# A change to a kernel

A Trainium2 kernel in raw Bass. Each change is traced through the code before it is run; then its result is given, and at the end why.

## The inputs

From the reference program:

~~~python
kernel_name = 'mk_flamingo_gated_d1_seqx_r4_157ac0'
~~~

The reference program's inputs, by name, type and shape:

~~~text
x: float32 [32, 128, 512]
ctx_2048: float32 [32, 128, 512]
g_xattn: float32 [1]
g_ffn: float32 [1]
L0_xattn_Wq: float32 [512, 512]
L0_xattn_bq: float32 [512]
L0_xattn_Wk: float32 [512, 512]
L0_xattn_bk: float32 [512]
L0_xattn_Wv: float32 [512, 512]
L0_xattn_bv: float32 [512]
L0_xattn_Wo: float32 [512, 512]
L0_xattn_bo: float32 [512]
L0_ffn_weight: float32 [512, 512]
L0_ffn_bias: float32 [512]
L0_ffn_x_tensor_scale: float32 []
~~~

## The kernel

This version passes the check below. Parts that the changes do not touch are left out, as marked.

~~~python
from contextlib import ExitStack
import concourse.bass as bass
from concourse import mybir
F32 = mybir.dt.float32
F32R = mybir.dt.float32r
BF16 = mybir.dt.bfloat16
I32 = mybir.dt.int32
ALU = mybir.AluOpType
ACT = mybir.ActivationFunctionType
AX_X = mybir.AxisListType.X
UNROLL = 4
EPS = 1e-5
EXPONENT = 0x7F800000
F8_MAX, F4_MAX = 448.0, 6.0
MASKED = -1e30
class Tile:
    def __init__(self, n, k):
        self.n, self.k = n, k
    def __sub__(self, d):
        return Tile(self.n, self.k - d)
    def __add__(self, d):
        return Tile(self.n, self.k + d)
    def done(self, each=1, ring=1):
        at = (self.k // ring + 1) * each
        return at if self.n is None else self.n * (UNROLL // ring * each) + at
    def link(self, each, j):
        return self.done(each) - (each - j)
    def index(self):
        return self.k if self.n is None else self.n * UNROLL + self.k
def build(nc, x, ctx_in, g_xattn, g_ffn, Wq, bq, Wk, bk, Wv, bv, Wo, bo, Wf, bf, x_scale, out):
    NT, P, D = x.shape
    H, HD = 16, 32
    KC = D // P
    QD = 32
    NQ = P // QD
    NPI = 4
    PAIR = 2 * H
    BLK = 16
    NB = D // BLK
    LAST = NT + 2
    LOOP0 = 6
    LOOPS = (NT - 2 - LOOP0) // UNROLL
    LOOP1 = LOOP0 + UNROLL * LOOPS
    LN, QS = 5, 8
    T0 = Tile(None, 0)
    def valid(t):
        return t.n is not None or 0 <= t.k < NT
    def wait(eng, sem, t, each=1, ring=1):
        if valid(t):
            eng.wait_ge(sem, t.done(each, ring))
    with ExitStack() as stack:
        def sb(name, shape, dt=F32):
            return stack.enter_context(nc.sbuf_tensor(name, shape, dt))
        def sem(name):
            return stack.enter_context(nc.semaphore(name))
        ident = sb("ident", [P, P])
        ident16 = sb("ident16", [P, P], BF16)
        onesR = sb("onesR", [P, P], F32R)
        maskA = sb("maskA", [P, P], BF16)
        maskB = sb("maskB", [P, D], BF16)
        WTh = [sb(f"WTh_{w}", [P, KC, D], F32R) for w in "qkvo"]
        WTl = [sb(f"WTl_{w}", [P, KC, D], F32R) for w in "qkvo"]
        WfT = sb("WfT", [P, KC, D], BF16)
        bias = [sb(f"bias_{w}", [P, D], F32R) for w in "qk"]
        bvB = sb("bvB", [P, D])
        gbo = sb("gbo", [P, D])
        gbf = sb("gbf", [P, D])
        braw = sb("braw", [P, 2, D])
        half = sb("half", [P, 1])
        g2 = sb("g2", [P, 2])
        tg = sb("tg", [P, 2])
# ... lines 72 to 79 left out
        xTh, xTl = sb("xTh", [P, D], F32R), sb("xTl", [P, D], F32R)
        cTh, cTl = sb("cTh", [P, D], F32R), sb("cTl", [P, D], F32R)
        QA = sb("QA", [P, 2, D])
        KA = sb("KA", [P, D])
        KBD = sb("KBD", [P, NQ, D])
        vN = sb("vN", [P, 2, D])
        v_dram = nc.dram_tensor("v_scratch", [2, P, D], F32, kind="Internal").ap()
        VV = sb("VV", [P, 2, D])
        sx = sb("sx", [P, D])
        pe_ = sb("probs", [P, D])
        pn = sb("probs_n", [P, D])
        PT = sb("PT", [P, D])
        PBD = sb("PBD", [P, NQ, D])
        oN = sb("oN", [P, D])
        oTh, oTl = sb("oTh", [P, D], F32R), sb("oTl", [P, D], F32R)
        x1 = sb("x1", [P, D])
        x1b = sb("x1b", [P, 2, D])
        xh2 = sb("xh2", [P, D])
        yq = sb("yq", [P, D])
# ... lines 99 to 107 left out
        ssum = sb("ssum", [P, H])
        srec = sb("srec", [P, H])
        ln1 = sb("ln1", [P, 16])
        ln2 = sb("ln2", [P, 16])
        blk = sb("blk", [P, 8, NB])
        bhi = [oTh, oTl]
        wraw = [sb("wraw0", [P, KC, D]), sb("wraw1", [P, KC, D]), KBD, PBD]
        wraw.append(wraw[0])
        wblk = braw[:, :, :].rearrange("p a (i b) -> p (a i) b", b=KC * NB)
        wf = wraw[4][:, :, :].rearrange("p a k -> p (a k)")
        wy = wraw[1][:, :, :].rearrange("p a k -> p (a k)")
        wdq = wf.bitcast(BF16)[:, 0:KC * D]
        def wb(i):
            return wblk[:, i, :]
        banks = [stack.enter_context(nc.psum_tensor(f"bank{b}", [P, D], F32)) for b in range(8)]
        b_Wo, b_cT, b_Q, b_K, b_V, b_S, b_PV, b_oT = banks
        b_xT, b_F = b_oT, b_K
        WF_BANK = [b_K, b_Wo]
        b_dT = b_cT[:, 0:D // 2].bitcast(BF16)
        W_BANK = [0, 1, 2, 3, 4, 5, 6, 0, 5, 6, 0, 5, 0, 6, 0, 6]
        def bank_free(m):
            return max([n + 1 for n in range(m) if W_BANK[n] == W_BANK[m]], default=0)
        x_in = [sem("x_in0"), sem("x_in1")]
        c_in = [sem("c_in0"), sem("c_in1")]
        v_out = [sem("v_out0"), sem("v_out1")]
        v_in = [sem("v_in0"), sem("v_in1")]
        stored = [sem("stored0"), sem("stored1")]
        small_in, bqk_in, gbo_in, bv_in, gbf_in = sem("small_in"), sem("bqk_in"), sem("gbo_in"), sem("bv_in"), sem("gbf_in")
        w_in, wz = [sem(f"w_in{i}") for i in range(5)], sem("wz")
        set_pool, set_dve, set_act, set_pe = sem("set_pool"), sem("set_dve"), sem("set_act"), sem("set_pe")
        set_hi, set_lo, wq_dve, wq_pool = sem("set_hi"), sem("set_lo"), sem("wq_dve"), sem("wq_pool")
        set_wf, kbd_zero, pbd_zero = sem("set_wf"), sem("kbd_zero"), sem("pbd_zero")
        ln1_dve, ln1_ag, ln1_pow, xhat_ok, xb_ok = sem("ln1_dve"), sem("ln1_ag"), sem("ln1_pow"), sem("xhat_ok"), sem("xb_ok")
        xT_mm, xT_hi, xT_lo = sem("xT_mm"), sem("xT_hi"), sem("xT_lo")
        cT_mm, cT_hi, cT_lo = sem("cT_mm"), sem("cT_hi"), sem("cT_lo")
        Q_mm, K_mm, V_mm = sem("Q_mm"), sem("K_mm"), sem("V_mm")
        QA_ok, KA_ok, KBD_ok, vN_ok, vraw_ok = sem("QA_ok"), sem("KA_ok"), sem("KBD_ok"), sem("vN_ok"), sem("vraw_ok")
        S_mm, max_ok, sx_ok, exp_ok = sem("S_mm"), sem("max_ok"), sem("sx_ok"), sem("exp_ok")
        sum_ok, rec_ok, pn_ok, PT_ok, PBD_ok = sem("sum_ok"), sem("rec_ok"), sem("pn_ok"), sem("PT_ok"), sem("PBD_ok")
        PV_mm, oN_ok, oT_mm, oT_hi, oT_lo = sem("PV_mm"), sem("oN_ok"), sem("oT_mm"), sem("oT_hi"), sem("oT_lo")
        Wo_mm, x1_ok, x1b_ok = sem("Wo_mm"), sem("x1_ok"), sem("x1b_ok")
        ln2_ag, ln2_std = sem("ln2_ag"), sem("ln2_std")
        ln2_dve, ln2_pow, xh2_ok, blk_ok = sem("ln2_dve"), sem("ln2_pow"), sem("xh2_ok"), sem("blk_ok")
        y_ok, ex_ok, cq_ok, sq_ok, rq_ok = sem("y_ok"), sem("ex_ok"), sem("cq_ok"), sem("sq_ok"), sem("rq_ok")
        xdq_ok, dT_mm, xdT_ok, F_mm = sem("xdq_ok"), sem("dT_mm"), sem("xdT_ok"), sem("F_mm")
        fs_ok, out_ok = sem("fs_ok"), sem("out_ok")
        def blocks(ap):
            return ap.rearrange("p (b k) -> p b k", k=BLK)
        def per_block(ap, nb=NB):
            return ap.unsqueeze(2).to_broadcast([P, nb, BLK])
        def groups(ap):
            return ap.rearrange("p (b g) -> p b g", g=PAIR)
        def per_group(ap):
            return ap.unsqueeze(2).to_broadcast([P, H, PAIR])
        def by_head(ap):
            return ap.rearrange("p (h d) -> p h d", d=HD)
        def by_token(ap):
            return ap.rearrange("p (v h) -> p h v", h=H)
        def steps(eng, step, setup=()):
            for s in range(LOOP0):
                step(Tile(None, s))
                if s < len(setup):
                    setup[s]()
            with eng.Fori(0, LOOPS) as n:
                for u in range(UNROLL):
                    step(Tile(n, LOOP0 + u))
            for s in range(LOOP1, LAST + 1):
                step(Tile(None, s))
        block = stack.enter_context(nc.Block())
        @block.sync
        def _(sp):
            def load_w(i, w):
                sp.dma_start(wraw[i][:, :, :], w.rearrange("(a p) k -> p a k", p=P)).then_inc(w_in[i], 16)
            def dram_row(t):
                return t.index() if t.n is None else sp.snap(t.index())
            def load_x(t):
                src = x[dram_row(t), :, :]
                wait(sp, xhat_ok, t - 2)
                wait(sp, xb_ok, t - 2)
                sp.dma_start(xin[:, t.k % 2, :], src).then_inc(x_in[t.k % 2], 16)
            def load_c(t):
                src = ctx_in[dram_row(t), :, :]
                wait(sp, cT_mm, t - 2)
                sp.dma_start(cin[:, t.k % 2, :], src).then_inc(c_in[t.k % 2], 16)
            def load_rows(dst, src, signal):
                sp.dma_start(dst[:, :], src.unsqueeze(0).to_broadcast([P, D])).then_inc(signal, 16)
            load_x(T0)
            load_w(0, Wq)
            load_c(T0)
            load_w(1, Wk)
            load_w(2, Wv)
            load_rows(gbo, bo, gbo_in)
            load_x(T0 + 1)
            load_rows(bvB, bv, bv_in)
            load_c(T0 + 1)
            load_w(3, Wo)
            load_rows(gbf, bf, gbf_in)
            sp.wait_ge(set_pe, KC)
            load_w(4, Wf)
            def step(s):
                if valid(s + 2):
                    load_x(s + 2)
                if valid(s):
                    wait(sp, PV_mm, s - 2)
                if valid(s + 2):
                    load_c(s + 2)
                t = s
                if valid(t):
                    slot = t.k % 2
                    wait(sp, v_in[slot], t - 2, 16, 2)
                    sp.wait_ge(vN_ok, t.done())
                    sp.dma_start(v_dram[slot], vN[:, slot, :]).then_inc(v_out[slot], 16)
                    sp.wait_ge(v_out[slot], t.done(16, 2))
                    sp.dma_start(VV[:, slot, :].rearrange("p (q d) -> p q d", d=HD),
                                 v_dram[slot].rearrange("(q m) (g d) -> (m g) q d", m=2 * NQ, g=H))\
                        .then_inc(v_in[slot], 16)
                t = s - 3
                if valid(t):
                    dst = out[dram_row(t), :, :]
                    sp.wait_ge(out_ok, t.done())
                    sp.dma_start(dst, obuf[:, t.k % 2, :]).then_inc(stored[t.k % 2], 16)
            steps(sp, step)
            for slot in range(2):
                sp.wait_ge(stored[slot], 16 * (NT // 2))
        @block.gpsimd
        def _(pool):
# ... lines 234 to 239 left out
            pool.tensor_copy(ident16[:, :], ident[:, :]).then_inc(set_pool, 1)
            def first_rsqrt(t, stats, chain, signal):
                pool.wait_ge(chain, t.link(LN, 2))
                pool.tensor_tensor(stats[:, 9:10], stats[:, 8:9], half[:, :], ALU.pow).then_inc(signal, 1)
            def residual(t):
                wait(pool, x1_ok, t - 4)
                if t.n is None and t.k == 0:
                    pool.wait_ge(set_dve, 4)
                pool.tensor_tensor(xb[:, t.k % 4, :], xin[:, t.k % 2, :], gbo[:, :], ALU.add).then_inc(xb_ok, 1)
            def wait_normalise(t):
                pool.wait_ge(ln1_dve, t.done(LN))
                wait(pool, xT_mm, t - 2)
            def normalise(t):
                pool.tensor_scalar(xhat[:, t.k % 2, :], xin[:, t.k % 2, :], ln1[:, 11:12], ln1[:, 12:13],
                                   ALU.add, ALU.mult).then_inc(xhat_ok, 1)
            def step(s):
                t = s + 1
# ... lines 257 to 261 left out
                if valid(t):
                    pool.wait_ge(sq_ok, t.done())
                    wait(pool, xdq_ok, t - 1)
                    pool.tensor_tensor(rq[:, :], sq[:, :], cq[:, :], ALU.subtract).then_inc(rq_ok, 1)
                t = s + 1
                if valid(t):
                    normalise(t)
                if s.n is None and s.k == 0:
                    pool.wait_ge(set_pe, 3 * KC)
                    pool.memset(KBD[:, :, :], 0.0).then_inc(kbd_zero, 1)
                if s.n is None and s.k == 1:
                    pool.wait_ge(wq_dve, 3)
# ... lines 274 to 276 left out
                if valid(t):
                    pool.wait_ge(rec_ok, t.done())
                    wait(pool, PT_ok, t - 1)
                    pool.tensor_tensor(groups(pn[:, :]), groups(pe_[:, :]), per_group(srec[:, :]),
                                       ALU.mult).then_inc(pn_ok, 1)
                t = s - 2
                if valid(t):
                    first_rsqrt(t, ln2, ln2_dve, ln2_pow)
                    wait(pool, out_ok, t - 2)
                    if t.n is None and t.k == 0:
                        pool.wait_ge(set_dve, 5)
                    pool.tensor_tensor(x1b[:, t.k % 2, :], x1[:, :], gbf[:, :], ALU.add).then_inc(x1b_ok, 1)
                t = s
                if valid(t):
                    pool.wait_ge(vraw_ok, t.done())
                    if t.n is None and t.k == 0:
                        pool.wait_ge(bv_in, 16)
                    pool.tensor_tensor(vN[:, t.k % 2, :], vN[:, t.k % 2, :], bvB[:, :], ALU.add).then_inc(vN_ok, 1)
                t = s - 3
                if valid(t):
                    pool.wait_ge(fs_ok, t.done())
                    wait(pool, stored[t.k % 2], t - 2, 16, 2)
                    pool.tensor_tensor(obuf[:, t.k % 2, :], fs[:, :], x1b[:, t.k % 2, :], ALU.add)\
                        .then_inc(out_ok, 1)
                t = s - 2
                if valid(t):
                    pool.wait_ge(blk_ok, t.done(QS))
                    wait(pool, sq_ok, t - 1)
                    pool.tensor_tensor(blocks(yq[:, :]), blocks(xh2[:, :]), per_block(blk[:, 7, :]),
                                       ALU.mult).then_inc(y_ok, 1)
            def behind_step0():
                pool.wait_ge(set_pe, 4 * KC)
                pool.memset(PBD[:, :, :], 0.0).then_inc(pbd_zero, 1)
                pool.wait_ge(wq_dve, 2)
                pool.partition_all_reduce(wst[:, 1:2], wst[:, 0:1], P, bass.bass_isa.ReduceOp.max)\
                    .then_inc(wq_pool, 1)
# ... lines 313 to 316 left out
            steps(pool, step, [behind_step0])
        @block.scalar
        def _(act):
            for b, src in enumerate((bq, bk)):
                act.dma_start(braw[0:QD + 1:QD, b, :], src.unsqueeze(0).to_broadcast([2, D])).then_inc(bqk_in, 16)
            for dst, src in ((g2[:, 0:1], g_xattn), (g2[:, 1:2], g_ffn)):
                act.dma_start(dst, src.unsqueeze(0).to_broadcast([P, 1])).then_inc(small_in, 16)
            act.dma_start(ts[:, :], x_scale.to_broadcast([P, 1])).then_inc(small_in, 16)
            def high(i):
                for k in range(KC):
                    m = KC * i + k
                    act.wait_ge(set_pe, m + 1)
                    act.activation(WTh[i][:, k, :], banks[W_BANK[m]][:, :], ACT.Copy).then_inc(set_hi, 1)
            def high_x(t):
                act.wait_ge(xT_mm, t.done())
                wait(act, Q_mm, t - 1)
                act.activation(xTh[:, :], b_xT[:, :], ACT.Copy).then_inc(xT_hi, 1)
            def high_ctx(t):
                act.wait_ge(cT_mm, t.done())
                wait(act, V_mm, t - 1)
                act.activation(cTh[:, :], b_cT[:, :], ACT.Copy).then_inc(cT_hi, 1)
            def weight_f():
                for part, bank in enumerate(WF_BANK):
                    act.wait_ge(set_pe, 4 * KC + part + 1)
                    act.activation(WfT[:, 2 * part:2 * part + 2, :].rearrange("p a n -> p (a n)"),
                                   bank[:, :].bitcast(BF16), ACT.Copy).then_inc(set_wf, 1)
            def step(s):
                t = s - 2
                if valid(t):
                    act.wait_ge(oT_mm, t.done())
                    wait(act, Wo_mm, t - 1)
                    act.activation(oTh[:, :], b_oT[:, :], ACT.Copy).then_inc(oT_hi, 1)
                t = s - 1
                if valid(t):
                    act.wait_ge(sx_ok, t.done())
                    wait(act, pn_ok, t - 1)
                    act.activation(pe_[:, :], sx[:, :], ACT.Exp).then_inc(exp_ok, 1)
                t = s
                if valid(t):
                    act.wait_ge(KA_ok, t.done())
                    wait(act, S_mm, t - 1)
                    if t.n is None and t.k == 0:
                        act.wait_ge(kbd_zero, 1)
                    for j in range(NQ // 2):
                        q = slice(QD * j, QD * j + QD)
                        act.activation(KBD[q, j, :], KA[q, :], ACT.Copy)
                t = s - 3
                if valid(t):
                    act.wait_ge(dT_mm, t.done())
                    wait(act, F_mm, t - 1)
                    act.activation(xdT[:, :], b_dT, ACT.Copy).then_inc(xdT_ok, 1)
                if valid(s + 1):
                    high_x(s + 1)
# ... lines 370 to 384 left out
                if valid(t):
                    act.wait_ge(ln2_std, t.done())
                    wait(act, y_ok, t - 1)
                    act.activation(xh2[:, :], x1[:, :], ACT.Identity, bias=ln2[:, 11:12],
                                   scale=ln2[:, 12:13]).then_inc(xh2_ok, 1)
                t = s
                if valid(t):
                    act.wait_ge(V_mm, t.done())
                    wait(act, v_out[t.k % 2], t - 2, 16, 2)
                    act.activation(vN[:, t.k % 2, :], b_V[:, :], ACT.Copy).then_inc(vraw_ok, 1)
                t = s - 3
                if valid(t):
                    act.wait_ge(F_mm, t.done())
                    wait(act, out_ok, t - 1)
                    act.activation(fs[:, :], b_F[:, :], ACT.Copy, scale=oscale[:, :]).then_inc(fs_ok, 1)
                if valid(s + 1):
                    high_ctx(s + 1)
                t = s
                if valid(t):
                    for j in range(NQ // 2, NQ):
                        q = slice(QD * j, QD * j + QD)
                        last = act.activation(KBD[q, j, :], KA[q, :], ACT.Copy)
                    last.then_inc(KBD_ok, 1)
            high_x(T0)
            high(0)
            act.wait_ge(bqk_in, 16 * 2)
            act.wait_ge(set_dve, 1)
            for b in range(2):
                act.activation(bias[b][0:1, :], braw[0:1, b, :], ACT.Copy).then_inc(set_act, 1)
                act.activation(bhi[b][QD:QD + 1, :], braw[QD:QD + 1, b, :], ACT.Copy).then_inc(set_act, 1)
            act.wait_ge(small_in, 16 * 3)
            act.activation(tg[:, :], g2[:, :], ACT.Tanh).then_inc(set_act, 1)
            high(1)
            high_ctx(T0)
# ... lines 419 to 421 left out
        def _(dve):
            made = [0]
            def chain(ins):
                made[0] += 1
                ins.then_inc(wz, 1)
                dve.wait_ge(wz, made[0])
            def link(ins, signal, t, each, j):
                ins.then_inc(signal, 1)
                dve.wait_ge(signal, t.link(each, j))
            for z in (maskA[:, :], maskB[:, :]):
                dve.memset(z, 0.0)
            for b in range(2):
                dve.memset(bias[b][:, :].bitcast(F32), 0.0)
            chain(dve.memset(onesR[:, :].bitcast(F32), 1.0))
            for row, r in ((0, 0), (QD, 1)):
                dve.memset(maskA[row:row + 1, :].rearrange("p (c r h) -> p c r h", r=2, h=H)[:, :, r, :], 1.0)
                last = dve.memset(maskB[row:row + 1, :].rearrange("p (b r g) -> p b r g", r=2, g=H)[:, :, 1 - r, :],
                                  MASKED)
            last.then_inc(set_dve, 1)
            def biases():
                for b in range(2):
                    dve.wait_ge(set_act, 2 + 2 * b)
                    dve.tensor_tensor(bias[b][QD:QD + 1, :], braw[QD:QD + 1, b, :], bhi[b][QD:QD + 1, :].bitcast(F32),
                                      ALU.subtract).then_inc(set_dve, 1)
            def gated(bias_rows, landed, gate):
                dve.wait_ge(landed, 16)
                dve.wait_ge(set_act, 5)
                dve.tensor_scalar(bias_rows[:, :], bias_rows[:, :], gate, None, ALU.mult).then_inc(set_dve, 1)
            def low(i):
                for k in range(KC):
                    m = KC * i + k
                    dve.wait_ge(set_hi, m + 1)
                    dve.tensor_tensor(WTl[i][:, k, :], banks[W_BANK[m]][:, :], WTh[i][:, k, :].bitcast(F32),
                                      ALU.subtract).then_inc(set_lo, 1)
            def weight_max():
                dve.wait_ge(w_in[4], 16)
                chain(dve.tensor_reduce(wb(0), blocks(wf), AX_X, ALU.max, apply_absolute_value=True))
                dve.tensor_reduce(wst[:, 0:1], wb(0), AX_X, ALU.max).then_inc(wq_dve, 2)
# ... lines 460 to 475 left out
            def weight_values():
                dve.wait_ge(wq_pool, 2)
                chain(dve.tensor_scalar(wf.bitcast(I32), wy.bitcast(I32), EXPONENT, None, ALU.bitwise_and))
                chain(dve.tensor_scalar(wf, wf, 1.0, 1.5 * 2.0 ** 22, ALU.max, ALU.mult))
                chain(dve.scalar_tensor_tensor(out=wy, in0=wy, scalar=-F4_MAX, in1=wf, op0=ALU.max, op1=ALU.add))
            def weight_values_out():
                chain(dve.tensor_tensor(wy, wy, wf, ALU.subtract))
                dve.scalar_tensor_tensor(out=blocks(wdq), in0=blocks(wy), scalar=F4_MAX, in1=per_block(wb(5), KC * NB),
                                         op0=ALU.min, op1=ALU.mult).then_inc(wq_dve, 1)
            def aggregate(t, w, links, ag):
                dve.wait_ge(links, t.link(LN, 1))
                dve.memset(w[:, 14:15], 0.0)
                dve.bn_aggr(w[:, 6:8], w[:, 0:6]).then_inc(ag, 1)
            def variance(t, w, links, ag):
                dve.wait_ge(ag, t.done())
                dve.tensor_scalar(w[:, 8:9], w[:, 7:8], EPS, None, ALU.add).then_inc(links, 1)
            def newton(t, w, links, power, mean):
                dve.wait_ge(power, t.done())
                dve.scalar_tensor_tensor(out=w[:, 10:11], in0=w[:, 9:10], scalar=w[:, 8:9], in1=w[:, 9:10],
                                         op0=ALU.mult, op1=ALU.mult).then_inc(links, 1)
                mean()
                dve.wait_ge(links, t.link(LN, 3))
                link(dve.tensor_scalar(w[:, 13:14], w[:, 10:11], -0.5, 1.5, ALU.mult, ALU.add), links, t, LN, 4)
                dve.tensor_tensor(w[:, 12:13], w[:, 9:10], w[:, 13:14], ALU.mult).then_inc(links, 1)
            def ln1_stats(t):
                dve.wait_ge(x_in[t.k % 2], t.done(16, 2))
                wait(dve, xhat_ok, t - 1)
                dve.bn_stats(ln1[:, 0:6], xin[:, t.k % 2, :]).then_inc(ln1_dve, 1)
            def ln1_aggregate(t):
                aggregate(t, ln1, ln1_dve, ln1_ag)
            def ln1_variance(t):
                variance(t, ln1, ln1_dve, ln1_ag)
            def ln1_scale(t):
                newton(t, ln1, ln1_dve, ln1_pow,
                       lambda: dve.tensor_scalar(ln1[:, 11:12], ln1[:, 6:7], -1.0, None, ALU.mult))
            def low_ctx(t):
                dve.wait_ge(cT_hi, t.done())
                dve.tensor_tensor(cTl[:, :], b_cT[:, :], cTh[:, :].bitcast(F32), ALU.subtract).then_inc(cT_lo, 1)
            def low_x(t):
                dve.wait_ge(xT_hi, t.done())
                wait(dve, Q_mm, t - 1)
                dve.tensor_tensor(xTl[:, :], b_xT[:, :], xTh[:, :].bitcast(F32), ALU.subtract).then_inc(xT_lo, 1)
            def step(s):
                t = s - 2
                if valid(t):
                    dve.wait_ge(PV_mm, t.done())
                    wait(dve, oT_mm, t - 1)
                    dve.transpose(by_head(oN[:, :]), by_token(b_PV[:, :])).then_inc(oN_ok, 1)
                if valid(s + 1):
                    ln1_stats(s + 1)
                t = s - 3
                if valid(t):
                    dve.wait_ge(y_ok, t.done())
                    wait(dve, rq_ok, t - 1)
                    dve.tensor_scalar(ex[:, :].bitcast(I32), yq[:, :].bitcast(I32), EXPONENT, None,
                                      ALU.bitwise_and).then_inc(ex_ok, 1)
# ... lines 532 to 534 left out
                if valid(t):
                    dve.wait_ge(ex_ok, t.done())
                    dve.tensor_scalar(cq[:, :], ex[:, :], 1.0, 1.5 * 2.0 ** 22, ALU.max, ALU.mult).then_inc(cq_ok, 1)
                if valid(s + 1):
                    ln1_variance(s + 1)
                t = s - 3
                if valid(t):
                    dve.wait_ge(cq_ok, t.done())
                    dve.scalar_tensor_tensor(out=sq[:, :], in0=yq[:, :], scalar=-F4_MAX, in1=cq[:, :],
                                             op0=ALU.max, op1=ALU.add).then_inc(sq_ok, 1)
                if valid(s + 1):
                    ln1_scale(s + 1)
# ... lines 547 to 551 left out
                if valid(t):
                    dve.wait_ge(S_mm, t.done())
                    dve.tensor_reduce(smax[:, :], groups(b_S[:, :]), AX_X, ALU.max).then_inc(max_ok, 1)
                    dve.wait_ge(max_ok, t.done())
                    wait(dve, exp_ok, t - 1)
                    dve.tensor_tensor(groups(sx[:, :]), groups(b_S[:, :]), per_group(smax[:, :]),
                                      ALU.subtract).then_inc(sx_ok, 1)
                t = s - 2
                if valid(t):
                    dve.wait_ge(oT_hi, t.done())
                    wait(dve, Wo_mm, t - 1)
                    dve.tensor_tensor(oTl[:, :], b_oT[:, :], oTh[:, :].bitcast(F32), ALU.subtract).then_inc(oT_lo, 1)
                t = s - 3
                if valid(t):
                    dve.wait_ge(rq_ok, t.done())
                    wait(dve, dT_mm, t - 1)
                    dve.scalar_tensor_tensor(out=blocks(xdq[:, :]), in0=blocks(rq[:, :]), scalar=F4_MAX,
                                             in1=per_block(blk[:, 5, :]), op0=ALU.min, op1=ALU.mult)\
                        .then_inc(xdq_ok, 1)
                t = s - 1
                if valid(t):
                    dve.wait_ge(exp_ok, t.done())
                    dve.tensor_reduce(ssum[:, :], groups(pe_[:, :]), AX_X, ALU.add).then_inc(sum_ok, 1)
                    dve.wait_ge(sum_ok, t.done())
                    wait(dve, pn_ok, t - 1)
                    dve.reciprocal(srec[:, :], ssum[:, :]).then_inc(rec_ok, 1)
                t = s
                if valid(t):
                    dve.wait_ge(K_mm, t.done())
                    wait(dve, KBD_ok, t - 1)
                    dve.transpose(by_token(KA[:, :]), by_head(b_K[:, :])).then_inc(KA_ok, 1)
                t = s - 1
                if valid(t):
                    dve.wait_ge(pn_ok, t.done())
                    wait(dve, PBD_ok, t - 1)
                    dve.transpose(PT[:, :], pn[:, :]).then_inc(PT_ok, 1)
                t = s - 2
                if valid(t):
# ... lines 590 to 593 left out
                    dve.scalar_tensor_tensor(out=x1[:, :], in0=b_Wo[:, :], scalar=tg[:, 0:1], in1=xb[:, t.k % 4, :],
                                             op0=ALU.mult, op1=ALU.add).then_inc(x1_ok, 1)
                t = s - 2
                if valid(t):
# ... lines 598 to 602 left out
                    low_x(s + 1)
                if s.n is None and s.k == 0:
                    low(3)
                t = s - 2
                if valid(t):
                    newton(t, ln2, ln2_dve, ln2_pow,
                           lambda: dve.scalar_tensor_tensor(out=ln2[:, 15:16], in0=ln2[:, 6:7], scalar=-1.0,
                                                            in1=ln2[:, 9:10], op0=ALU.mult, op1=ALU.mult))
                    dve.tensor_tensor(ln2[:, 11:12], ln2[:, 15:16], ln2[:, 13:14], ALU.mult).then_inc(ln2_std, 1)
                t = s
                if valid(t):
                    dve.wait_ge(Q_mm, t.done())
                    wait(dve, S_mm, t - 2)
                    dve.transpose(by_token(QA[:, t.k % 2, :]), by_head(b_Q[:, :])).then_inc(QA_ok, 1)
                t = s - 2
                if valid(t):
                    def b(i):
                        return blk[:, i, :]
                    dve.wait_ge(xh2_ok, t.done())
                    dve.tensor_reduce(b(0), blocks(xh2[:, :]), AX_X, ALU.max, apply_absolute_value=True)\
                        .then_inc(blk_ok, 1)
                if valid(s + 1):
                    low_ctx(s + 1)
                if valid(t):
                    dve.wait_ge(blk_ok, t.link(QS, 1))
                    link(dve.tensor_scalar(b(1), b(0), k6[:, 0:1], F8_MAX, ALU.mult, ALU.min), blk_ok, t, QS, 2)
                    link(dve.tensor_scalar(b(2).bitcast(I32), b(1).bitcast(I32), EXPONENT, None, ALU.bitwise_and),
# ... lines 630 to 634 left out
                    link(dve.tensor_scalar(b(6), b(5), 2.0 ** -9, ts[:, :], ALU.max, ALU.mult), blk_ok, t, QS, 7)
                    wait(dve, y_ok, t - 1)
                    dve.reciprocal(b(7), b(6)).then_inc(blk_ok, 1)
            ln1_stats(T0)
            ln1_aggregate(T0)
            ln1_variance(T0)
            ln1_scale(T0)
            low_x(T0)
            low(0)
            biases()
            low(1)
            low_ctx(T0)
            gated(gbo, gbo_in, tg[:, 0:1])
            def behind_step0():
                gated(gbf, gbf_in, tg[:, 1:2])
                weight_max()
            steps(dve, step, [behind_step0, weight_values, weight_values_out])
        @block.tensor
        def _(pe):
            def weight(i):
                pe.wait_ge(w_in[i], 16)
                for k in range(KC):
                    m = KC * i + k
                    if bank_free(m):
                        pe.wait_ge(set_lo, bank_free(m))
                    for a in range(KC):
                        last = pe.transpose(banks[W_BANK[m]][:, P * a:P * a + P], wraw[i][:, a, P * k:P * k + P],
                                            ident[:, :])
                    last.then_inc(set_pe, 1)
            def weight_f():
                rows = wdq.rearrange("p (a k) -> p a k", a=KC)
                pe.wait_ge(wq_dve, 4)
                for part, bank in enumerate(WF_BANK):
                    if part == 0:
                        pe.wait_ge(KA_ok, 4)
                    else:
                        pe.wait_ge(x1_ok, 2)
# ... lines 672 to 677 left out
            def transpose_x(t):
                pe.wait_ge(xhat_ok, t.done())
                if valid(t - 3):
                    pe.wait_ge(oT_lo, (t - 3).done())
                else:
                    wait(pe, xT_lo, t - 1)
                for k in range(KC):
                    last = pe.transpose(b_xT[:, P * k:P * k + P], xhat[:, t.k % 2, P * k:P * k + P], ident[:, :])
                last.then_inc(xT_mm, 1)
            def transpose_ctx(t):
                pe.wait_ge(c_in[t.k % 2], t.done(16, 2))
                if valid(t - 4):
                    pe.wait_ge(xdT_ok, (t - 4).done())
                elif valid(t - 1):
                    pe.wait_ge(cT_lo, (t - 1).done())
                else:
                    pe.wait_ge(set_lo, 2)
                for k in range(KC):
                    last = pe.transpose(b_cT[:, P * k:P * k + P], cin[:, t.k % 2, P * k:P * k + P], ident[:, :])
                last.then_inc(cT_mm, 1)
            def project(bank, hi, lo, i, signal, b=None):
                if b is not None:
                    pe.matmul(bank[:, :], onesR[:, :], b[:, :], start=True, stop=False)
                for k in range(KC):
                    h_, l_ = hi[:, P * k:P * k + P], lo[:, P * k:P * k + P]
                    pe.matmul(bank[:, :], h_, WTh[i][:, k, :], start=(b is None and k == 0), stop=False)
                    pe.matmul(bank[:, :], h_, WTl[i][:, k, :], start=False, stop=False)
                    last = pe.matmul(bank[:, :], l_, WTh[i][:, k, :], start=False, stop=(k == KC - 1))
                last.then_inc(signal, 1)
            def step(s):
                t = s
                if valid(t):
                    if t.n is None and t.k == 0:
                        pe.wait_ge(set_dve, 3)
                        pe.wait_ge(set_act, 4)
                        pe.wait_ge(set_lo, KC)
                    pe.wait_ge(xT_lo, t.done())
                    wait(pe, QA_ok, t - 1)
                    project(b_Q, xTh, xTl, 0, Q_mm, bias[0])
                t = s - 1
                if valid(t):
                    pe.wait_ge(KBD_ok, t.done())
                    pe.wait_ge(QA_ok, t.done())
                    if valid(t - 1):
                        pe.wait_ge(sx_ok, (t - 1).done())
                    else:
                        pe.wait_ge(set_dve, 1)
                        pe.wait_ge(set_lo, 3 * KC)
                    pe.matmul(b_S[:, :], maskA[:, :], maskB[:, :], start=True, stop=False, skip_group_check=True)
                    for pair in range(NPI * NQ):
                        pi, c = pair // NQ, pair % NQ
                        cols = slice(PAIR * pair, PAIR * pair + PAIR)
                        last = pe.matmul(b_S[QD * c:QD * c + QD, P * pi:P * pi + P], QA[:, t.k % 2, cols],
                                         KBD[:, :, cols], start=False, stop=(pair == NPI * NQ - 1),
                                         skip_group_check=True)
                    last.then_inc(S_mm, 1)
                t = s - 2
                if valid(t):
# ... lines 736 to 744 left out
                if valid(t):
# ... lines 746 to 750 left out
                        pe.wait_ge(fs_ok, (t - 4).done())
                    else:
                        wait(pe, KA_ok, t - 1)
                    project(b_K, cTh, cTl, 1, K_mm, bias[1])
                t = s - 2
                if valid(t):
                    pe.wait_ge(oT_lo, t.done())
# ... lines 758 to 765 left out
                if valid(t):
                    pe.wait_ge(xdq_ok, t.done())
                    if valid(t + 3):
                        pe.wait_ge(cT_lo, (t + 3).done())
                    else:
                        pe.wait_ge(xdT_ok, (t - 1).done())
                    for k in range(KC):
                        last = pe.transpose(b_dT[:, P * k:P * k + P], xdq[:, P * k:P * k + P], ident16[:, :])
                    last.then_inc(dT_mm, 1)
                if valid(s + 1):
                    transpose_x(s + 1)
# ... lines 777 to 781 left out
                if valid(t):
                    if t.n is None and t.k == 0:
                        pe.wait_ge(set_lo, 3 * KC)
                    wait(pe, vraw_ok, t - 1)
                    project(b_V, cTh, cTl, 2, V_mm)
                t = s - 3
                if valid(t):
# ... lines 789 to 791 left out
                    if valid(t + 3):
                        pe.wait_ge(KA_ok, (t + 3).done())
                    else:
                        pe.wait_ge(fs_ok, (t - 1).done())
# ... lines 796 to 822 left out
_INS = ["x", "ctx_2048", "g_xattn", "g_ffn", "L0_xattn_Wq", "L0_xattn_bq", "L0_xattn_Wk", "L0_xattn_bk",
        "L0_xattn_Wv", "L0_xattn_bv", "L0_xattn_Wo", "L0_xattn_bo", "L0_ffn_weight", "L0_ffn_bias",
        "L0_ffn_x_tensor_scale"]
def kernel(**inputs):
# ... lines 827 to 832 left out
    for name in _INS:
# ... lines 834 to 837 left out
        args.append(nc.dram_tensor(f"in_{name}", a.shape, _mybir.dt.from_np(a.dtype), kind="ExternalInput").ap())
    shape = arrays["in_x"].shape
    args.append(nc.dram_tensor("out", shape, _mybir.dt.from_np(_np.dtype("float32")), kind="ExternalOutput").ap())
# ... lines 841 to 844 left out
~~~

## The check

Each version is built for the chip and then run in the instruction-level simulator with its race detector on. The run must end, and the outputs must be finite and agree with the reference within bounds. A version can fail by a data race, a semaphore race, a deadlock, NaN or inf, wrong values, a read of memory that it has not written, or a refusal by the build. The simulator fills memory that was never written with NaN and refuses most reads of bytes that still belong to an earlier tile. The race detector takes semaphore waits and drains, with what follows from them, as order. Queue order serves between TensorE's matmuls and transposes, except in the row-tile case below; on another engine it does not order a compute instruction's write after an earlier compute instruction's read, whatever the distance. It also counts as data races, when nothing orders them, two engines on one PSUM bank and 32-partition quadrant, reads included; two matmuls from different row tiles of one tiling mode into one bank and quadrant; and two Pool instructions in which different Q7 cores both read or both write the same 16 partitions, the cores being counted from each operand's start partition. A wait on an engine's compute instruction covers its earlier compute instructions. Most reads of SBUF or PSUM bytes last written under another tensor's name are refused, padding included.

## Change 1, to the kernel above

~~~diff
--- before.py
+++ after.py
@@ -55,17 +55,16 @@
             return stack.enter_context(nc.semaphore(name))
         ident = sb("ident", [P, P])
         ident16 = sb("ident16", [P, P], BF16)
-        onesR = sb("onesR", [P, P], F32R)
         maskA = sb("maskA", [P, P], BF16)
         maskB = sb("maskB", [P, D], BF16)
         WTh = [sb(f"WTh_{w}", [P, KC, D], F32R) for w in "qkvo"]
         WTl = [sb(f"WTl_{w}", [P, KC, D], F32R) for w in "qkvo"]
         WfT = sb("WfT", [P, KC, D], BF16)
-        bias = [sb(f"bias_{w}", [P, D], F32R) for w in "qk"]
+        bqA, bkA = sb("bqA", [P, D]), sb("bkA", [P, D])
         bvB = sb("bvB", [P, D])
         gbo = sb("gbo", [P, D])
         gbf = sb("gbf", [P, D])
-        braw = sb("braw", [P, 2, D])
+        wblk = sb("wblk", [P, 8, KC * NB])
         half = sb("half", [P, 1])
         g2 = sb("g2", [P, 2])
         tg = sb("tg", [P, 2])
@@ -110,10 +109,8 @@
         ln1 = sb("ln1", [P, 16])
         ln2 = sb("ln2", [P, 16])
         blk = sb("blk", [P, 8, NB])
-        bhi = [oTh, oTl]
         wraw = [sb("wraw0", [P, KC, D]), sb("wraw1", [P, KC, D]), KBD, PBD]
         wraw.append(wraw[0])
-        wblk = braw[:, :, :].rearrange("p a (i b) -> p (a i) b", b=KC * NB)
         wf = wraw[4][:, :, :].rearrange("p a k -> p (a k)")
         wy = wraw[1][:, :, :].rearrange("p a k -> p (a k)")
         wdq = wf.bitcast(BF16)[:, 0:KC * D]
@@ -132,7 +129,7 @@
         v_out = [sem("v_out0"), sem("v_out1")]
         v_in = [sem("v_in0"), sem("v_in1")]
         stored = [sem("stored0"), sem("stored1")]
-        small_in, bqk_in, gbo_in, bv_in, gbf_in = sem("small_in"), sem("bqk_in"), sem("gbo_in"), sem("bv_in"), sem("gbf_in")
+        small_in, bq_in, bk_in, gbo_in, bv_in, gbf_in = sem("small_in"), sem("bq_in"), sem("bk_in"), sem("gbo_in"), sem("bv_in"), sem("gbf_in")
         w_in, wz = [sem(f"w_in{i}") for i in range(5)], sem("wz")
         set_pool, set_dve, set_act, set_pe = sem("set_pool"), sem("set_dve"), sem("set_act"), sem("set_pe")
         set_hi, set_lo, wq_dve, wq_pool = sem("set_hi"), sem("set_lo"), sem("wq_dve"), sem("wq_pool")
@@ -141,7 +138,7 @@
         xT_mm, xT_hi, xT_lo = sem("xT_mm"), sem("xT_hi"), sem("xT_lo")
         cT_mm, cT_hi, cT_lo = sem("cT_mm"), sem("cT_hi"), sem("cT_lo")
         Q_mm, K_mm, V_mm = sem("Q_mm"), sem("K_mm"), sem("V_mm")
-        QA_ok, KA_ok, KBD_ok, vN_ok, vraw_ok = sem("QA_ok"), sem("KA_ok"), sem("KBD_ok"), sem("vN_ok"), sem("vraw_ok")
+        QA_ok, KA_ok, Qb_ok, Kb_ok, KBD_ok, vN_ok, vraw_ok, bias_ok = sem("QA_ok"), sem("KA_ok"), sem("Qb_ok"), sem("Kb_ok"), sem("KBD_ok"), sem("vN_ok"), sem("vraw_ok"), sem("bias_ok")
         S_mm, max_ok, sx_ok, exp_ok = sem("S_mm"), sem("max_ok"), sem("sx_ok"), sem("exp_ok")
         sum_ok, rec_ok, pn_ok, PT_ok, PBD_ok = sem("sum_ok"), sem("rec_ok"), sem("pn_ok"), sem("PT_ok"), sem("PBD_ok")
         PV_mm, oN_ok, oT_mm, oT_hi, oT_lo = sem("PV_mm"), sem("oN_ok"), sem("oT_mm"), sem("oT_hi"), sem("oT_lo")
@@ -201,6 +198,8 @@
             load_rows(bvB, bv, bv_in)
             load_c(T0 + 1)
             load_w(3, Wo)
+            load_rows(pe_, bq, bq_in)
+            load_rows(pn, bk, bk_in)
             load_rows(gbf, bf, gbf_in)
             sp.wait_ge(set_pe, KC)
             load_w(4, Wf)
@@ -244,7 +243,7 @@
             def residual(t):
                 wait(pool, x1_ok, t - 4)
                 if t.n is None and t.k == 0:
-                    pool.wait_ge(set_dve, 4)
+                    pool.wait_ge(set_dve, 2)
                 pool.tensor_tensor(xb[:, t.k % 4, :], xin[:, t.k % 2, :], gbo[:, :], ALU.add).then_inc(xb_ok, 1)
             def wait_normalise(t):
                 pool.wait_ge(ln1_dve, t.done(LN))
@@ -279,31 +278,41 @@
                     wait(pool, PT_ok, t - 1)
                     pool.tensor_tensor(groups(pn[:, :]), groups(pe_[:, :]), per_group(srec[:, :]),
                                        ALU.mult).then_inc(pn_ok, 1)
+                t = s
+                if valid(t):
+                    if t.n is None and t.k == 0:
+                        pool.wait_ge(bias_ok, 2)
+                    pool.wait_ge(KA_ok, t.done())
+                    pool.tensor_tensor(KA[:, :], KA[:, :], bkA[:, :], ALU.add).then_inc(Kb_ok, 1)
                 t = s - 2
                 if valid(t):
                     first_rsqrt(t, ln2, ln2_dve, ln2_pow)
                     wait(pool, out_ok, t - 2)
                     if t.n is None and t.k == 0:
-                        pool.wait_ge(set_dve, 5)
+                        pool.wait_ge(set_dve, 3)
                     pool.tensor_tensor(x1b[:, t.k % 2, :], x1[:, :], gbf[:, :], ALU.add).then_inc(x1b_ok, 1)
+                t = s
+                if valid(t):
+                    pool.wait_ge(QA_ok, t.done())
+                    pool.tensor_tensor(QA[:, t.k % 2, :], QA[:, t.k % 2, :], bqA[:, :], ALU.add).then_inc(Qb_ok, 1)
                 t = s
                 if valid(t):
                     pool.wait_ge(vraw_ok, t.done())
                     if t.n is None and t.k == 0:
                         pool.wait_ge(bv_in, 16)
                     pool.tensor_tensor(vN[:, t.k % 2, :], vN[:, t.k % 2, :], bvB[:, :], ALU.add).then_inc(vN_ok, 1)
+                t = s - 2
+                if valid(t):
+                    pool.wait_ge(blk_ok, t.done(QS))
+                    wait(pool, sq_ok, t - 1)
+                    pool.tensor_tensor(blocks(yq[:, :]), blocks(xh2[:, :]), per_block(blk[:, 7, :]),
+                                       ALU.mult).then_inc(y_ok, 1)
                 t = s - 3
                 if valid(t):
                     pool.wait_ge(fs_ok, t.done())
                     wait(pool, stored[t.k % 2], t - 2, 16, 2)
                     pool.tensor_tensor(obuf[:, t.k % 2, :], fs[:, :], x1b[:, t.k % 2, :], ALU.add)\
                         .then_inc(out_ok, 1)
-                t = s - 2
-                if valid(t):
-                    pool.wait_ge(blk_ok, t.done(QS))
-                    wait(pool, sq_ok, t - 1)
-                    pool.tensor_tensor(blocks(yq[:, :]), blocks(xh2[:, :]), per_block(blk[:, 7, :]),
-                                       ALU.mult).then_inc(y_ok, 1)
             def behind_step0():
                 pool.wait_ge(set_pe, 4 * KC)
                 pool.memset(PBD[:, :, :], 0.0).then_inc(pbd_zero, 1)
@@ -317,8 +326,6 @@
             steps(pool, step, [behind_step0])
         @block.scalar
         def _(act):
-            for b, src in enumerate((bq, bk)):
-                act.dma_start(braw[0:QD + 1:QD, b, :], src.unsqueeze(0).to_broadcast([2, D])).then_inc(bqk_in, 16)
             for dst, src in ((g2[:, 0:1], g_xattn), (g2[:, 1:2], g_ffn)):
                 act.dma_start(dst, src.unsqueeze(0).to_broadcast([P, 1])).then_inc(small_in, 16)
             act.dma_start(ts[:, :], x_scale.to_broadcast([P, 1])).then_inc(small_in, 16)
@@ -351,15 +358,6 @@
                     act.wait_ge(sx_ok, t.done())
                     wait(act, pn_ok, t - 1)
                     act.activation(pe_[:, :], sx[:, :], ACT.Exp).then_inc(exp_ok, 1)
-                t = s
-                if valid(t):
-                    act.wait_ge(KA_ok, t.done())
-                    wait(act, S_mm, t - 1)
-                    if t.n is None and t.k == 0:
-                        act.wait_ge(kbd_zero, 1)
-                    for j in range(NQ // 2):
-                        q = slice(QD * j, QD * j + QD)
-                        act.activation(KBD[q, j, :], KA[q, :], ACT.Copy)
                 t = s - 3
                 if valid(t):
                     act.wait_ge(dT_mm, t.done())
@@ -389,6 +387,15 @@
                                    scale=ln2[:, 12:13]).then_inc(xh2_ok, 1)
                 t = s
                 if valid(t):
+                    act.wait_ge(Kb_ok, t.done())
+                    wait(act, S_mm, t - 1)
+                    if t.n is None and t.k == 0:
+                        act.wait_ge(kbd_zero, 1)
+                    act.activation(KBD[0:QD, 0, :], KA[0:QD, :], ACT.Copy)
+                if valid(s + 1):
+                    high_ctx(s + 1)
+                t = s
+                if valid(t):
                     act.wait_ge(V_mm, t.done())
                     wait(act, v_out[t.k % 2], t - 2, 16, 2)
                     act.activation(vN[:, t.k % 2, :], b_V[:, :], ACT.Copy).then_inc(vraw_ok, 1)
@@ -397,21 +404,14 @@
                     act.wait_ge(F_mm, t.done())
                     wait(act, out_ok, t - 1)
                     act.activation(fs[:, :], b_F[:, :], ACT.Copy, scale=oscale[:, :]).then_inc(fs_ok, 1)
-                if valid(s + 1):
-                    high_ctx(s + 1)
-                t = s
-                if valid(t):
-                    for j in range(NQ // 2, NQ):
+                t = s
+                if valid(t):
+                    for j in range(1, NQ):
                         q = slice(QD * j, QD * j + QD)
                         last = act.activation(KBD[q, j, :], KA[q, :], ACT.Copy)
                     last.then_inc(KBD_ok, 1)
             high_x(T0)
             high(0)
-            act.wait_ge(bqk_in, 16 * 2)
-            act.wait_ge(set_dve, 1)
-            for b in range(2):
-                act.activation(bias[b][0:1, :], braw[0:1, b, :], ACT.Copy).then_inc(set_act, 1)
-                act.activation(bhi[b][QD:QD + 1, :], braw[QD:QD + 1, b, :], ACT.Copy).then_inc(set_act, 1)
             act.wait_ge(small_in, 16 * 3)
             act.activation(tg[:, :], g2[:, :], ACT.Tanh).then_inc(set_act, 1)
             high(1)
@@ -428,24 +428,20 @@
             def link(ins, signal, t, each, j):
                 ins.then_inc(signal, 1)
                 dve.wait_ge(signal, t.link(each, j))
-            for z in (maskA[:, :], maskB[:, :]):
-                dve.memset(z, 0.0)
-            for b in range(2):
-                dve.memset(bias[b][:, :].bitcast(F32), 0.0)
-            chain(dve.memset(onesR[:, :].bitcast(F32), 1.0))
+            dve.memset(maskA[:, :], 0.0)
+            chain(dve.memset(maskB[:, :], 0.0))
             for row, r in ((0, 0), (QD, 1)):
                 dve.memset(maskA[row:row + 1, :].rearrange("p (c r h) -> p c r h", r=2, h=H)[:, :, r, :], 1.0)
                 last = dve.memset(maskB[row:row + 1, :].rearrange("p (b r g) -> p b r g", r=2, g=H)[:, :, 1 - r, :],
                                   MASKED)
             last.then_inc(set_dve, 1)
             def biases():
-                for b in range(2):
-                    dve.wait_ge(set_act, 2 + 2 * b)
-                    dve.tensor_tensor(bias[b][QD:QD + 1, :], braw[QD:QD + 1, b, :], bhi[b][QD:QD + 1, :].bitcast(F32),
-                                      ALU.subtract).then_inc(set_dve, 1)
+                for raw, dst, landed in ((pe_, bqA, bq_in), (pn, bkA, bk_in)):
+                    dve.wait_ge(landed, 16)
+                    dve.transpose(by_token(dst[:, :]), by_head(raw[:, :])).then_inc(bias_ok, 1)
             def gated(bias_rows, landed, gate):
                 dve.wait_ge(landed, 16)
-                dve.wait_ge(set_act, 5)
+                dve.wait_ge(set_act, 1)
                 dve.tensor_scalar(bias_rows[:, :], bias_rows[:, :], gate, None, ALU.mult).then_inc(set_dve, 1)
             def low(i):
                 for k in range(KC):
@@ -561,6 +557,18 @@
                     dve.wait_ge(oT_hi, t.done())
                     wait(dve, Wo_mm, t - 1)
                     dve.tensor_tensor(oTl[:, :], b_oT[:, :], oTh[:, :].bitcast(F32), ALU.subtract).then_inc(oT_lo, 1)
+                t = s - 1
+                if valid(t):
+                    dve.wait_ge(exp_ok, t.done())
+                    dve.tensor_reduce(ssum[:, :], groups(pe_[:, :]), AX_X, ALU.add).then_inc(sum_ok, 1)
+                    dve.wait_ge(sum_ok, t.done())
+                    wait(dve, pn_ok, t - 1)
+                    dve.reciprocal(srec[:, :], ssum[:, :]).then_inc(rec_ok, 1)
+                t = s
+                if valid(t):
+                    dve.wait_ge(K_mm, t.done())
+                    wait(dve, KBD_ok, t - 1)
+                    dve.transpose(by_token(KA[:, :]), by_head(b_K[:, :])).then_inc(KA_ok, 1)
                 t = s - 3
                 if valid(t):
                     dve.wait_ge(rq_ok, t.done())
@@ -570,18 +578,6 @@
                         .then_inc(xdq_ok, 1)
                 t = s - 1
                 if valid(t):
-                    dve.wait_ge(exp_ok, t.done())
-                    dve.tensor_reduce(ssum[:, :], groups(pe_[:, :]), AX_X, ALU.add).then_inc(sum_ok, 1)
-                    dve.wait_ge(sum_ok, t.done())
-                    wait(dve, pn_ok, t - 1)
-                    dve.reciprocal(srec[:, :], ssum[:, :]).then_inc(rec_ok, 1)
-                t = s
-                if valid(t):
-                    dve.wait_ge(K_mm, t.done())
-                    wait(dve, KBD_ok, t - 1)
-                    dve.transpose(by_token(KA[:, :]), by_head(b_K[:, :])).then_inc(KA_ok, 1)
-                t = s - 1
-                if valid(t):
                     dve.wait_ge(pn_ok, t.done())
                     wait(dve, PBD_ok, t - 1)
                     dve.transpose(PT[:, :], pn[:, :]).then_inc(PT_ok, 1)
@@ -603,6 +599,7 @@
                     low_x(s + 1)
                 if s.n is None and s.k == 0:
                     low(3)
+                    biases()
                 t = s - 2
                 if valid(t):
                     newton(t, ln2, ln2_dve, ln2_pow,
@@ -641,7 +638,6 @@
             ln1_scale(T0)
             low_x(T0)
             low(0)
-            biases()
             low(1)
             low_ctx(T0)
             gated(gbo, gbo_in, tg[:, 0:1])
@@ -695,12 +691,10 @@
                 for k in range(KC):
                     last = pe.transpose(b_cT[:, P * k:P * k + P], cin[:, t.k % 2, P * k:P * k + P], ident[:, :])
                 last.then_inc(cT_mm, 1)
-            def project(bank, hi, lo, i, signal, b=None):
-                if b is not None:
-                    pe.matmul(bank[:, :], onesR[:, :], b[:, :], start=True, stop=False)
+            def project(bank, hi, lo, i, signal):
                 for k in range(KC):
                     h_, l_ = hi[:, P * k:P * k + P], lo[:, P * k:P * k + P]
-                    pe.matmul(bank[:, :], h_, WTh[i][:, k, :], start=(b is None and k == 0), stop=False)
+                    pe.matmul(bank[:, :], h_, WTh[i][:, k, :], start=(k == 0), stop=False)
                     pe.matmul(bank[:, :], h_, WTl[i][:, k, :], start=False, stop=False)
                     last = pe.matmul(bank[:, :], l_, WTh[i][:, k, :], start=False, stop=(k == KC - 1))
                 last.then_inc(signal, 1)
@@ -708,16 +702,14 @@
                 t = s
                 if valid(t):
                     if t.n is None and t.k == 0:
-                        pe.wait_ge(set_dve, 3)
-                        pe.wait_ge(set_act, 4)
                         pe.wait_ge(set_lo, KC)
                     pe.wait_ge(xT_lo, t.done())
                     wait(pe, QA_ok, t - 1)
-                    project(b_Q, xTh, xTl, 0, Q_mm, bias[0])
+                    project(b_Q, xTh, xTl, 0, Q_mm)
                 t = s - 1
                 if valid(t):
                     pe.wait_ge(KBD_ok, t.done())
-                    pe.wait_ge(QA_ok, t.done())
+                    pe.wait_ge(Qb_ok, t.done())
                     if valid(t - 1):
                         pe.wait_ge(sx_ok, (t - 1).done())
                     else:
@@ -751,7 +743,7 @@
                         pe.wait_ge(fs_ok, (t - 4).done())
                     else:
                         wait(pe, KA_ok, t - 1)
-                    project(b_K, cTh, cTl, 1, K_mm, bias[1])
+                    project(b_K, cTh, cTl, 1, K_mm)
                 t = s - 2
                 if valid(t):
                     pe.wait_ge(oT_lo, t.done())
~~~

### Trace

**Step 1. The hunks in order.**
- Buffers: `onesR` and the two F32R `bias` tensors go; `bqA`, `bkA` [P, D] F32 come; `braw` becomes `wblk` [P, 8, KC*NB]; `bhi` and the `wblk` view go.
- Semaphores: `bqk_in` splits into `bq_in`, `bk_in`; `Qb_ok`, `Kb_ok`, `bias_ok` are new.
- Sync: bq lands in `pe_`, bk in `pn`, before `gbf`.
- Pool: `set_dve` thresholds 4→2 and 5→3; in-place adds on `KA` and `QA`; the `yq` multiply moves ahead of the `obuf` add.
- ACT: bias DMAs and copies go; `KBD` copies become quadrant 0 late, then 1..3 last; `high_ctx(s + 1)` precedes the `vN` copy.
- DVE: fewer memsets; `biases()` transposes the raw rows and moves into step 0 after `low(3)`; `set_act` 5→1; softmax sums and `KA` move before `xdq`.
- PE: `project` loses its bias matmul; the step 0 waits on `set_dve` 3 and `set_act` 4 go; S waits `Qb_ok`.

**Step 2. Space and shapes.** D=512, KC=4, NB=32. `wblk` is 8*128*4 = 4096 B, as `braw` was 2*512*4. Two F32 rows replace two F32R rows, and `onesR` gives back 512 B. The total shrinks. `wb(i)` gives `wblk[:, i, :]`, [P, 128], as before.

**Step 3. Is the bias arithmetic equal?** The old matmul with all-ones weights added the hi and lo parts of bq to every row of `b_Q`, and `QA` was then `dve.transpose(by_token(QA), by_head(b_Q))`. Now `bqA` is `dve.transpose(by_token(dst), by_head(raw))` with every row of `raw` equal to bq. The transpose only permutes elements, so adding after it equals adding before it. The same holds for `bkA`. In `project`, `start=(k == 0)` sits on the first matmul into the bank, so the accumulation group still opens by clearing its bits, which the Trainium skill's PSUM page requires.

**Step 4. Who writes `pe_` and `pn` first?** DMAs write them under their own names, and nothing printed touches them earlier. DVE waits `landed` at 16, one DMA per semaphore. The next writer of `pe_` is ACT's Exp for tile 0, behind `sx_ok` 1. DVE issues that increment in step 1, after both bias transposes of step 0, and a wait on an engine's compute instruction covers its earlier compute instructions. Pool's `pn` write waits `rec_ok` 1, also a DVE step 1 increment, and Pool has already met `bias_ok` 2. Both reuses are ordered.

**Step 5. `KA` ownership.** DVE writes `KA` and increments `KA_ok`; Pool waits `KA_ok` t+1, adds, increments `Kb_ok`; ACT waits `Kb_ok`, copies quadrant 0, later quadrants 1..3, and the last copy increments `KBD_ok`. DVE's next write has `wait(dve, KBD_ok, t - 1)`, which covers all four reads and, through `Kb_ok`, Pool's add. Tile 0 adds the wait for `bias_ok` 2. In the loop each tile gives one `Kb_ok`, so `t.done()` matches. Closed by the `KBD_ok` wait.

**Step 6. `QA` ownership.** Slots alternate t%2. Pool waits `QA_ok`, adds, increments `Qb_ok`; PE's S waits `Qb_ok`. DVE rewrites the slot after `S_mm` t-2, which followed `Qb_ok` t-2. `b_Q` is still protected by `wait(pe, QA_ok, t - 1)`, since in the steps only DVE reads that bank. Ordered for tiles 0, 1, a loop tile and the last.

**Step 7. Renumbered constants.** `set_dve` is now 1 (masks), 2 (`gbo`), 3 (`gbf`), all from DVE; Pool's `residual` waits 2 and `x1b` waits 3. `set_act` has one printed increment, after Tanh, and `gated` waits 1. The mask memsets: `chain` on `maskB` covers the `maskA` memset before it, and `made` stays at 1. PE loses `set_dve` 3, but S still waits `set_dve` 1 for the masks, and Q keeps `set_lo` 4, which covers bank 2 (m=2). Consistent.

**Step 8. Does step 0 deadlock?** Pool's first `KA` add waits `bias_ok` 2, so DVE must pass `low_x(1)` and `low(3)`. `low_x(1)` needs `xhat_ok` for tile 1; Pool's `normalise` stands before the add. `low(3)` needs ACT's `high(3)`, whose call is in left-out lines; no printed line after ACT's new `Kb_ok` wait calls it within the step, so the unseen call stands at or before lines 370 to 384 or before `steps`. ACT's `Kb_ok` wait comes after those. `kbd_zero` is issued by Pool before the add. The bq and bk DMAs stand in Sync's list ahead of its `set_pe` wait. No cycle shows.

**Step 9. Does a middle step s deadlock?** Pool: `pn`(s-1), `KA` add(s), rsqrt(s-2), `QA` add(s), `vN` add(s), `yq`(s-2), `obuf`(s-3). DVE: sums(s-1), `KA`(s), `xdq`(s-3), PT(s-1), x1(s-2), newton(s-2), `QA`(s), block maxima, `low_ctx`(s+1), scales.
- `KA`(s) needs `K_mm`(s) and `KBD_ok`(s-1), the latter from ACT's previous step.
- newton needs `ln2_pow`(s-2), which Pool issues before its `QA` add.
- PT needs `pn_ok`(s-1), issued before the `KA` add.
- ACT: `high_ctx`(s+1) needs `V_mm`(s) and `cT_mm`(s+1). V(s) waits `vraw_ok`(s-1), from the previous step; the transpose waits `xdT_ok`(s-3), earlier in this ACT step. Neither needs the `vN` copy now behind it.
- `xdT`(s-3) needs `xdq`(s-3), now behind `KA`(s); PE issues K(s) before dT(s-3), and the sums need `exp_ok`(s-1), which ACT issues first.
- `yq`(s-2) needs `blk_ok`, behind `low_ctx`(s+1), behind `high_ctx`(s+1), behind `Kb_ok`(s), already issued.
- `fs`(s-3) needs `F_mm`(s-3), which needs `KA_ok`(s).

The order is acyclic. At the end, `valid` drops tiles evenly.

**Step 10. Did a moved block carry an implied order?** Swapping `yq` and `obuf` means `y_ok` no longer covers `obuf`(s-3). The `obuf` readers and writers use explicit waits: `out_ok` for the store, for `fs` and for `x1b`, and `stored` for the slot. `yq` keeps `sq_ok` t-1, `xh2` keeps `y_ok` t-1, `srec` keeps `pn_ok` t-1, `cTh` keeps `V_mm` t-1. On `b_K`, DVE's read is fenced by `K_mm`, and F by `KA_ok` t+3.

**Step 11. Operand rules.** Pool's new adds use only SBUF F32, all from partition 0, so each Q7 core keeps its own 16 partitions and no quadrants differ. ACT's copies start at partitions 0, 32, 64, 96. New semaphores bring the printed total to about 89.

**Step 12. Weighing.** kernel, step, weight_f and weight_scales are partly left out, so the verdict rests on printed lines. The riskiest new access is Pool's in-place add on `KA` between DVE and ACT; `KA_ok`, `Kb_ok` and `KBD_ok` t-1 close it. No fault was found; the forecast is that it passes, with the remaining doubt in step 0's unseen weight ordering.

Verdict before the run: it passes the check (chance of passing: 87 in 100).

### Result

The version passed the check.

## Why change 1 passed

A near version deadlocked:

~~~text
DeadlockException: Deadlock detected!
simulate(): machine quiescent with 8 timeline(s) still parked — deadlock:
  Core 0: ACT waits for PL, PL waits for DVE, DVE waits for ACT.
  The program has branches, so an instruction said to be still to come may never run.
  Core 0: ACT is stuck at I-745 (EventSemaphore, just before kernel.py:394): Kb_ok (Sem150) is 0 and must be >= 1. PL I-303 (TensorTensor, kernel.py:286) would add 1, but comes 1 instruction after I-302, where PL is stuck; 11 more instructions would add to it.
[cut]
~~~

From that version to this one:

~~~diff
--- before.py
+++ after.py
@@ -600,4 +600,5 @@
                 if s.n is None and s.k == 0:
                     low(3)
+                    biases()
                 t = s - 2
                 if valid(t):
@@ -642,5 +643,4 @@
             gated(gbo, gbo_in, tg[:, 0:1])
             def behind_step0():
-                biases()
                 gated(gbf, gbf_in, tg[:, 1:2])
                 weight_max()
~~~

The tightest place is step 0, where three engines could wait in a ring. Pool's first `KA` add stands behind `pool.wait_ge(bias_ok, 2)`, and ACT's first `KBD` copy stands behind `act.wait_ge(Kb_ok, t.done())`. ACT issues `high_ctx(s + 1)` only after that copy, and DVE's `low_ctx(s + 1)` waits on its `cT_hi`. So DVE must give both `bias_ok` increments before it reaches `low_ctx(1)`. The call `biases()` directly after `low(3)` does that. Before it DVE needs the bq and bk DMAs and the earlier work of step 0, none of which is printed as needing `Kb_ok`.

In the near version `biases()` was the first call of `behind_step0`, which `steps` runs after the whole of step 0. DVE then had to pass `low_ctx(1)` first. The message shows the ring: ACT stuck with `Kb_ok` 0, needing 1; Pool stuck at I-302, one instruction before the add I-303; Pool waiting for DVE, DVE for ACT. I-302 is likely the `bias_ok` wait, and DVE's stop is likely the `cT_hi` wait in `low_ctx(1)`, since the text is cut.

The rule comes from the code: each engine's list meets its waits in order, so an increment placed behind a wait that depends on it never comes.

On a chip. No chip run of this version is shown, and a pass in the simulator leaves that open.

The trace in hindsight. Step 8 decided it: it asked what DVE must pass before `bias_ok` 2 and listed `low_x(1)` and `low(3)`, which is where `biases()` now stands. It did not tie this to the edge that step 9 states, "behind `high_ctx`(s+1), behind `Kb_ok`(s)", which makes any place after `low_ctx(1)` fatal in step 0. Step 12 put the main risk on the `KA` add's data order instead of on that wait.

The 89 semaphores and 4096 B recount correctly. Step 8 rested on left-out lines for where `high(3)` is called; the pass settles that doubt for the simulator: that call does not stand behind the ring.

To carry over. When a change adds a one-time setup wait to one engine's first step, list everything the signalling engine must pass before its increment, and check that none of it depends on an engine held behind the new wait.
